# A change to a kernel

A Trainium2 kernel in Tile. Each change is traced through the code before it is run; then its result is given, and at the end why.

## The inputs

From the reference program:

~~~python
kernel_name = 'mk_recurrent_d1_jaxref_r2_63b9a3'
_drawn_inputs = setup_inputs
def setup_inputs(seed: int=0):
    np.random.seed(seed)
    _w = jnp.asarray
    def _L0_attn_setup():
        import jax, jax.numpy as jnp
        import numpy as np
        import math
        B, L, D, N = (8, 2048, 512, 16)
        key = jax.random.key(seed)
        k1, k2, k3, k4, k5, k6 = jax.random.split(key, 6)
        return {'x': jax.random.normal(k1, (B, L, D), dtype=jnp.float32), 'delta': jax.random.normal(k2, (D, N, 1), dtype=jnp.float32), 'alpha': jax.random.normal(k3, (D, N, 1), dtype=jnp.float32), 'beta': jax.random.normal(k4, (D, N, 1), dtype=jnp.float32), 'gamma': jax.random.normal(k5, (D, N), dtype=jnp.float32), 'omega': jax.random.normal(k6, (D,), dtype=jnp.float32)}
    _L0_attn_in = _L0_attn_setup()
    def _L0_ffn_setup():
        import jax, jax.numpy as jnp
        import numpy as np
        D_MODEL = 512
        NUM_EXPERTS = 8
        TOP_K = 2
        key = jax.random.key(seed)
        ks = jax.random.split(key, 5)
        scale = 1.0 / np.sqrt(D_MODEL)
        x = jax.random.normal(ks[0], (4, 1024, D_MODEL), dtype=jnp.float32)
        We = jax.random.uniform(ks[1], (NUM_EXPERTS, D_MODEL, D_MODEL), jnp.float32, -scale, scale)
        be = jax.random.uniform(ks[2], (NUM_EXPERTS, D_MODEL), jnp.float32, -scale, scale)
        Wg = jax.random.uniform(ks[3], (NUM_EXPERTS, D_MODEL), jnp.float32, -scale, scale)
        bg = jax.random.uniform(ks[4], (NUM_EXPERTS,), jnp.float32, -scale, scale)
        return {'x': x, 'We': We, 'be': be, 'Wg': Wg, 'bg': bg}
    _L0_ffn_in = _L0_ffn_setup()
    _d = {'L0_attn_x': _L0_attn_in['x'], 'L0_attn_delta': _L0_attn_in['delta'], 'L0_attn_alpha': _L0_attn_in['alpha'], 'L0_attn_beta': _L0_attn_in['beta'], 'L0_attn_gamma': _L0_attn_in['gamma'], 'L0_attn_omega': _L0_attn_in['omega'], 'L0_ffn_We': _L0_ffn_in['We'], 'L0_ffn_be': _L0_ffn_in['be'], 'L0_ffn_Wg': _L0_ffn_in['Wg'], 'L0_ffn_bg': _L0_ffn_in['bg']}
    _x0 = _d['L0_attn_x']
    _d['L0_attn_x'] = jax.random.normal(jax.random.fold_in(jax.random.key(seed), 1), (2, 4096, 512), dtype=_x0.dtype)
    del _x0
    return _d
def setup_inputs(seed=0):
    import zlib
    import numpy as np
    out = dict(_drawn_inputs(seed))
    spreads = {}
    factors = {'L0_ffn_be': 4.592}
    for name, (base, spread) in spreads.items():
        noise = np.random.default_rng([zlib.crc32(name.encode()), seed]).standard_normal(out[name].shape)
        drawn = base * np.exp(spread * noise) if base else spread * noise
        out[name] = jnp.asarray(drawn.astype(out[name].dtype))
    for name, factor in factors.items():
        out[name] = (out[name] * factor).astype(out[name].dtype)
    return out
~~~

## The kernel

This version passes the check below. Parts that the changes do not touch are left out, as marked.

~~~python
from contextlib import ExitStack
import concourse.bass as bass
import concourse.tile as tile
from concourse import mybir
from concourse.masks import make_identity
from concourse._compat import with_exitstack
FP = mybir.dt.float32
BF = mybir.dt.bfloat16
U32 = mybir.dt.uint32
I32 = mybir.dt.int32
AF = mybir.ActivationFunctionType
ALU = mybir.AluOpType
AX = mybir.AxisListType
P = 128
EPS = 1e-5
SX = 4
DOUBLED = 2
TO_ACT = (1, 2)
IL = 2
AHEAD = 7
READY = 5
TURNED = 3
TABLES = 8
BEHIND = 2
EARLY = 2
NOWHERE = float(1 << 20)
class InOrder:
    def __init__(self, tc):
        self.tc = tc
        self.last = {}
        self.info = mybir.DependencyInfo(
            mybir.DependencyClass.NoSync, mybir.DependencyReason.SCHED_ONLY
        )
        for name in ("tensor", "vector", "scalar", "gpsimd", "sync"):
            setattr(self, name, InOrderEngine(self, getattr(tc.nc, name)))
    def follow(self, made):
        before = self.last.get(made.ins.engine)
        if before is not None:
            self.tc.add_manual_dep(made.ins, before.name, self.info, reason="in order")
        self.last[made.ins.engine] = made.ins
        return made
class InOrderEngine:
    def __init__(self, order, engine):
        self.order = order
        self.engine = engine
    def __getattr__(self, name):
        make = getattr(self.engine, name)
        return lambda *args, **kwargs: self.order.follow(make(*args, **kwargs))
@with_exitstack
def tile_ssm_then_moe(
# ... lines 51 to 60 left out
    out: bass.AP,
    n_batch: int,
):
    nc = tc.nc
    C, _, D = x_rev.shape
    T = C * P
    NE = w_e.shape[0]
    KD = D // P
    N = params.shape[2] * P // D
    GD = P // N
    G = D // GD
    CB = C // n_batch
    NT = C + NE - 1
    QD = D // 4
    GQ = QD // GD
    NR = 4
    NP = GD // NR
    NS = 4
    TB = 6
    H = P // 2
    NB2 = n_batch // 2
    PSUM = bass.MemoryType.PSUM
    const = ctx.enter_context(tc.tile_pool(name="const", bufs=1))
    dram = ctx.enter_context(tc.tile_pool(name="dram", bufs=1, space=bass.MemoryType.DRAM))
    k_dram = dram.tile([D // IL, 2 * H * IL], FP)
    s_dram = dram.tile([T, D + SX], FP)
    yx_dram = dram.tile([T, 2 * D], FP)
    ident = const.tile([P, P], FP)
    x_idx = [const.tile([P, NT], U32, name=f"x_idx{r}") for r in range(2)]
    o_idx = [const.tile([P, NT], U32, name=f"o_idx{r}") for r in range(2)]
    e_idx = [const.tile([P, NT], I32, name=f"e_idx{r}") for r in range(2)]
    eps = const.tile([P, 1], FP)
    lo = const.tile([P, 2, C], BF)
    hi = const.tile([P, 2, C], BF)
    iota_s = const.tile([P, P], BF)
    token = const.tile([P, C, 2], BF)
    io = InOrder(tc)
    make_identity(io, ident)
    sm = const.tile([P, 6, 12], FP)
    io.gpsimd.memset(eps, EPS)
    big = const.tile([P, 5, QD * C], FP)
    def bc(ap, *shape):
        return ap.to_broadcast(list(shape))
    w_sb = big[:, 1:3, :].rearrange("p i (e k d) -> p (i e) k d", k=KD, d=D)
    be_sb = big[:, 4, 0 : NE * D].rearrange("p (e d) -> p e d", d=D)
    spare = {4: NE * D, 3: 0, 0: 0}
    def buffers(n, region, width):
        at = spare[region]
        spare[region] = at + n * width
        assert spare[region] <= QD * C
        return [big[:, region, at + i * width : at + (i + 1) * width] for i in range(n)]
    FIRST = AHEAD + 1
# ... lines 113 to 120 left out
    def gather(to, of, idx):
        io.gpsimd.indirect_dma_start(
            out=to, out_offset=None, in_=of,
            in_offset=bass.IndirectOffsetOnAxis(ap=idx, axis=0),
        )
    puts = []
    def scatter(to, r, j, of):
        put = io.gpsimd.indirect_dma_start(
            out=to, out_offset=bass.IndirectOffsetOnAxis(ap=o_idx[r][:, j : j + 1], axis=0),
            in_=of, in_offset=None, bounds_check=T - 1, oob_is_err=False,
        )
        for before in puts:
            tc.declare_no_dep(
                put.ins, before.ins, reason="each token has one slot: other rows"
            )
        puts.append(put)
    held_e = {}
    def experts_of(r, j, engine):
        n = 4
        key = (r, j // n, engine)
        if key not in held_e:
            j0 = j // n * n
            j1 = min(j0 + n, NT)
            _, held_e[key] = nc.values_load_multi_w_load_instructions(
                e_idx[r][0:1, j0:j1], engines=[engine], min_val=0, max_val=NE - 1,
                skip_runtime_bounds_check_because="a count of NE - 1 comparisons",
            )
        return held_e[key][j % n]
    work_list = [(r, j) for r in range(2) for j in range(NT)]
    def x_of(i):
        r, j = work_list[i]
        if r == 1 and j < FIRST:
            return x_b[j]
        return yx_b[i % len(yx_b)][:, D : 2 * D]
    def fetch(i):
        r, j = work_list[i]
        if r == 0 or j < FIRST:
            gather(x_of(i), x, x_idx[r][:, j : j + 1])
        if r == 1:
            gather(sg_b[j % len(sg_b)], s_dram[:, :], x_idx[r][:, j : j + 1])
    def fetch_first(i):
        r, j = work_list[i]
        gather(yx_b[i % len(yx_b)], yx_dram[:, :], x_idx[r][:, j : j + 1])
    def mean_of(i):
        m = sm[:, i % 6, :]
        io.vector.bn_stats(m[:, 0:6], x_of(i))
        io.vector.bn_aggr(m[:, 6:8], m[:, 0:6])
        io.scalar.activation(m[:, 8:9], m[:, 7:8], AF.Sqrt, bias=eps)
    def normalise(i):
# ... lines 170 to 183 left out
        )
    def turn(i, pt):
        xn = xn_b[i % len(xn_b)]
        for k in range(KD):
            io.tensor.transpose(pt[:, k, :], xn[:, k * P : (k + 1) * P], ident)
        io.scalar.copy(xnT_b[i % len(xnT_b)], pt.rearrange("p k t -> p (k t)"))
    def expert(i, pe):
        r, j = work_list[i]
        e = experts_of(r, j, mybir.EngineType.PE)
        xnT = xnT_b[i % len(xnT_b)]
        for k in range(KD):
            io.tensor.matmul(
                pe, xnT[:, k * P : (k + 1) * P],
                w_sb[:, bass.ds(e, 1), k, :].rearrange("p e d -> p (e d)"),
                start=k == 0, stop=k == KD - 1,
            )
    def bias_of(i):
        r, j = work_list[i]
        e = experts_of(r, j, mybir.EngineType.DVE)
        return be_sb[:, bass.ds(e, 1), :].rearrange("p e d -> p (e d)")
    def weights_of(i):
        sg = sg_b[work_list[i][1] % len(sg_b)]
        return sg[:, D : D + 1], sg[:, D + 1 : D + 2]
    def end_first(i, pe):
        r, j = work_list[i]
        yx = yx_b[i % len(yx_b)]
        io.vector.tensor_add(yx[:, 0:D], pe, bias_of(i))
        scatter(yx_dram[:, :], r, j, yx)
    def take_first(i):
        w1, w2 = weights_of(i)
        io.scalar.activation(
            y_b[i % len(y_b)], yx_b[i % len(yx_b)][:, 0:D], AF.Copy, scale=w1
        )
    def add_bias(i):
        w1, w2 = weights_of(i)
        y = y_b[i % len(y_b)]
        io.vector.scalar_tensor_tensor(y, bias_of(i), w2, y, ALU.mult, ALU.add)
    def add_expert(i, pe):
        w1, w2 = weights_of(i)
        y = y_b[i % len(y_b)]
        io.vector.scalar_tensor_tensor(y, pe, w2, y, ALU.mult, ALU.add)
        io.scalar.activation(g_b[i % len(g_b)], y, AF.Silu)
    def put_out(i):
        r, j = work_list[i]
        g, o = g_b[i % len(g_b)], o_b[i % len(o_b)]
        io.vector.tensor_mul(g, g, sg_b[j % len(sg_b)][:, 0:D])
        io.vector.tensor_add(o, g, yx_b[i % len(yx_b)][:, D : 2 * D])
        scatter(out, r, j, o)
    tabs, made = {}, []
    BC = 4
    NM = C // BC
    def make(r, b, buffers_of):
        cs = slice(b * BC, (b + 1) * BC)
        at, hot, val = buffers_of(b)
# ... lines 238 to 250 left out
    def put(table):
        r, b, at, val = made.pop(0)
        if b == 0:
            tabs[r] = table.tile([P, 2, NT], FP, tag="rt", name=f"tab{r}")
        for j in range(BC):
            c = b * BC + j
            io.tensor.matmul(
                tabs[r].rearrange("p f j -> p (f j)"), at[:, j, :],
                val[:, j].rearrange("p f j -> p (f j)"), start=c == 0, stop=c == C - 1,
            )
    def table_end(r, ef):
        ts = tabs[r]
        row, none = ef[:, 0, :], ef[:, 1, :]
        io.vector.tensor_copy(none, ts[:, 1, :])
        io.vector.scalar_tensor_tensor(row, ts[:, 0, :], float(H), none, ALU.mult, ALU.add)
        io.vector.tensor_scalar(x_idx[r], row, float(-H), 0.0, ALU.add, ALU.max)
        io.vector.tensor_scalar(none, ts[:, 0, :], 0.0, NOWHERE + H, ALU.is_equal, ALU.mult)
        io.vector.scalar_tensor_tensor(o_idx[r], row, float(-H), none, ALU.add, ALU.add)
    with ExitStack() as ab:
        abc = ab.enter_context(tc.tile_pool(name="ab_const", bufs=1))
        xn = big[:, 0:4, :].rearrange("p i (d c) -> p (i d) c", c=C)
        xs = [big[:, i, :].rearrange("p (d c) -> p d c", c=C) for i in range(4)]
        steps = abc.tile([P, P + 1], FP)
        assert 2 * CB == C and NP * n_batch <= NE
        mask = abc.tile([P, NE, C], BF)
        carry = mask[:, 0 : NP * n_batch]
        lnq = abc.tile([P, G], FP)
        q_half = abc.tile([P, G], FP)
        coef_p = abc.tile([P, G, NP], FP)
        stats = abc.tile([P, C, 4], FP)
        gate_b = abc.tile([P, NE], FP)
        flip = abc.tile([P, P], FP)
        logits = abc.tile([P, C, NE], FP)
        toep_b = abc.tile([P, TB, GD, H], FP)
        came_b = abc.tile([P, NS * NP * 2 * C], FP)
        came = came_b.rearrange("p (i d s c) -> p i d s c", i=NS, d=NP, s=2)
        work = ab.enter_context(tc.tile_pool(name="ab_work", bufs=2))
        ps_w = ab.enter_context(tc.tile_pool(name="ps_w", bufs=1, space=PSUM))
        ps_y = ab.enter_context(tc.tile_pool(name="ps_y", bufs=NR + 2, space=PSUM))
        ps_r = ab.enter_context(tc.tile_pool(name="ps_r", bufs=1, space=PSUM))
        iota_e = abc.tile([P, NE], FP)
        iota_f = abc.tile([P, NT], FP)
        tri = abc.tile([P, P], BF)
        ones = abc.tile([P, P], BF)
        def toep_of(g, half):
            return toep_b[half * H : (half + 1) * H, g % TB].rearrange("p h t -> p (h t)")
        def load_toep(g):
            src = k_dram[g * GD // IL : (g + 1) * GD // IL, 0:H]
            io.sync.dma_start(
                out=toep_of(g, g % 2).rearrange("p (h t) -> p h t", h=GD // IL),
                in_=bass.AP(
                    src.tensor, src.offset, [[IL, H], [2 * H * IL, GD // IL], [1, H * IL]]
                ),
            )
            return toep_b[:, g % TB].rearrange("p h t -> p (h t)").rearrange(
                "p (h t i) -> p h i t", i=IL, t=H
            )
        def double_toep(g):
            copy = io.scalar.copy if g % NS in TO_ACT else io.gpsimd.tensor_copy
            copy(toep_of(g, 1 - g % 2), toep_of(g, g % 2))
        def powers_of(u):
            powers = work.tile([P, NS, P + 1], FP, tag="powers")
            for i in range(NS):
                g = u * NS + i
                io.scalar.activation(powers[:, i, :], steps, AF.Exp, scale=lnq[:, g : g + 1])
            return powers
        def decay_of(u, n):
            g = u * NS + 2 * n
            decay = work.tile([P, 2, NP * 2 * C], FP, tag="decay")
            for i in range(2):
                io.scalar.activation(
                    decay[:, i, :], carry.rearrange("p s c -> p (s c)"), AF.Copy,
                    scale=q_half[:, g + i : g + i + 1],
                )
            return decay
        def turn_powers(u, powers):
            pw = ps_w.tile([P, NS, P], FP, tag="hw", name="pw")
            for i in range(NS):
                io.tensor.transpose(pw[:, i, :], powers[:, i, 0:P], ident)
            w = work.tile([P, NS, P], FP, tag="w", bufs=1)
            io.scalar.copy(w, pw)
            return w
        def by_seq(ap):
            return ap.rearrange("p i d (b c) -> p (i d) b c", b=NB2)
        def states(u, w):
            gs = slice(u * NS, (u + 1) * NS)
            for s in range(2):
                half = slice(s * H, (s + 1) * H)
                ph = ps_y.tile([P, NS, NP, C], FP, tag="py", name="ph")
                for i in range(NS):
                    g = u * NS + i
                    for r in range(NR):
                        at = g % GQ * GD + r * NP
                        io.tensor.matmul(
                            ph[32 * r : 32 * r + 32, i, :, :], w[half, i, 32 * r : 32 * r + 32],
                            xs[g // GQ][half, at : at + NP, :], start=True, stop=True,
                        )
                io.vector.tensor_mul(
                    by_seq(came[:, :, :, s])[:, :, :, 1:], by_seq(ph)[:, :, :, : C // NB2 - 1],
                    bc(
                        coef_p[:, gs, :].rearrange("p g d -> p (g d)").unsqueeze(2).unsqueeze(3),
                        P, NS * NP, NB2, C // NB2 - 1,
                    ),
                )
        def scan(n, decay):
            two = came[:, 2 * n : 2 * n + 2].rearrange("p i d s c -> p (i d s c)")
            io.vector.tensor_tensor_scan(
                two, decay.rearrange("p i k -> p (i k)"), two, 0.0, ALU.mult, ALU.add
            )
        def banks():
            return [ps_y.tile([P, NS, NP, C], FP, tag="py", name=f"py{r}") for r in range(NR)]
        def from_states(u, pys, powers):
            for i in range(NS):
                for s in range(2):
                    for r in range(NR):
                        rows = slice(32 * r, 32 * r + 32)
                        io.tensor.matmul(
                            pys[r][s * H : (s + 1) * H, i], powers[rows, i, H + 1 : P + 1],
                            came[rows, i, :, s], start=False, stop=False,
                        )
        def from_chunks(u, i, pys, toep):
            g = u * NS + i
            for r in range(NR):
                for d in range(NP):
                    ch = r * NP + d
                    for s in range(2):
                        half = slice(s * H, (s + 1) * H)
                        io.tensor.matmul(
                            pys[r][half, i, d, :], toep[half, ch // IL, ch % IL],
                            xs[g // GQ][half, g % GQ * GD + ch, :],
                            start=i == 0 and d == 0, stop=i == NS - 1 and d == NP - 1,
                        )
        def outputs_end(u, sq, pys):
            to = sq.rearrange("p c (s i r d) -> p s r i d c", i=NS, r=NR, d=NP)
            for r in range(NR):
                copy = io.vector.tensor_copy if r == 1 else io.scalar.copy
                copy(
                    to[:, u * NS % GQ // NS, r].rearrange("p i d c -> p c i d"),
                    pys[r].rearrange("p i d c -> p c i d"),
                )
        with ExitStack() as ph0:
            su = ph0.enter_context(tc.tile_pool(name="setup", bufs=1))
            xtp = ph0.enter_context(tc.tile_pool(name="xnT", bufs=2))
            LC = 4
            NQ = C // LC
            NX = 4
# ... lines 397 to 400 left out
            def load(q):
                io.sync.dma_start(
                    out=xt_b[q % NX], in_=x_rev[q * LC : (q + 1) * LC].rearrange("c p d -> p c d")
                )
            par = su.tile([P, 4, G], FP)
            om = su.tile([P, KD], FP)
            wg_sb = su.tile([P, KD, 32], FP)
# ... lines 408 to 420 left out
            own = su.tile([P, GD], FP)
# ... lines 422 to 435 left out
            pa = su.tile([P, 2, G], FP)
            q = su.tile([P, G], FP)
            coef = su.tile([P, G], FP)
# ... lines 439 to 442 left out
            def stats_of(q):
                st = xtp.tile([P, LC, 6], FP, tag="st")
                for i in range(LC):
                    io.vector.bn_stats(st[:, i, :], xt_b[q % NX][:, i, :])
                    io.vector.bn_aggr(stats[:, q * LC + i, 2:4], st[:, i, :])
            KT = D // IL // P
            NB = 4 * IL
# ... lines 450 to 480 left out
            k_ps = ps_r.tile([P, KT, IL, H], FP, tag="rt", name="k_ps")
# ... lines 482 to 499 left out
            own_p = su.tile([P, NP], FP)
# ... lines 501 to 506 left out
            def kernel_out():
                io.vector.tensor_copy(kp[:, :, :, H - 1 : 2 * H - 1], k_ps)
                io.vector.tensor_add(
                    kp[:, :, :, H - 1], kp[:, :, :, H - 1],
                    om.rearrange("p (k i) -> p k i", i=IL),
                )
                io.sync.dma_start(
                    out=k_dram.rearrange("(k p) m -> p k m", p=P),
                    in_=kp_flat.rearrange("p (k m) -> p k m", k=KT),
                )
            def root(q):
                rstd = stats[:, q * LC : (q + 1) * LC, 3]
                io.scalar.activation(rstd, rstd, AF.Sqrt, bias=eps)
            def rest(q):
                mean, rstd = (stats[:, q * LC : (q + 1) * LC, i] for i in (2, 3))
                io.vector.reciprocal(rstd, rstd)
                io.vector.scalar_tensor_tensor(mean, mean, -1.0, rstd, ALU.mult, ALU.mult)
            def apply(q, i, engine):
                c = q * LC + i
                shift, rstd = stats[:, c, 2:3], stats[:, c, 3:4]
                to, of = xn[:, :, c], xt_b[q % NX][:, i, :]
                if engine is io.scalar:
                    engine.activation(to, of, AF.Identity, bias=shift, scale=rstd)
                else:
                    engine.tensor_scalar(to, of, rstd, shift, ALU.mult, ALU.add)
            def turn_chunk(q, i):
                pt = ps_y.tile([P, KD, P], FP, tag="py", name="pt")
                for k in range(KD):
                    io.tensor.transpose(
                        pt[:, k, :], xn[:, k * P : (k + 1) * P, q * LC + i], ident
                    )
                io.scalar.copy(xt_b[q % NX][:, i, :], pt.rearrange("p k t -> p (k t)"))
            lqs_of = {}
            def gate(q):
                xnT = xt_b[q % NX].rearrange("p c (k t) -> p c k t", k=KD)
                lq = ps_y.tile([P, P], FP, tag="py", name="lq")
                for k in range(KD):
                    for i in range(LC):
                        io.tensor.matmul(
                            lq[32 * i : 32 * i + 32, :], wg_sb[:, k, :], xnT[:, i, k, :],
                            start=k == 0, stop=k == KD - 1,
                        )
                lqs_of[q] = xtp.tile([P, P], FP, tag="lqs", name="lqs")
                io.vector.tensor_copy(lqs_of[q], lq)
            def gate_end(q):
                lt = ps_y.tile([P, LC, 32], FP, tag="py", name="lt")
                io.tensor.transpose(lt.rearrange("p c j -> p (c j)"), lqs_of.pop(q), ident)
                io.vector.tensor_add(
                    logits[:, q * LC : (q + 1) * LC, :], lt[:, :, 0:NE],
                    bc(gate_b.unsqueeze(1), P, LC, NE),
                )
            toeps = {}
            root(0)
            rest(0)
            for q in range(NQ):
                if q + 1 < NQ:
                    stats_of(q + 1)
                apply(q, 0, io.scalar)
                for i in range(1, LC):
                    apply(q, i, io.vector if i == 1 and q in (0, 7, 9, NQ - 1) else io.gpsimd)
                if q == 0:
                    kernel_out()
                if q >= 1:
                    for i in range(LC):
                        turn_chunk(q - 1, i)
                if q >= 2:
                    gate_end(q - 2)
                if q + 1 < NQ:
                    root(q + 1)
                    rest(q + 1)
                if q >= 1:
                    gate(q - 1)
                if q + 3 < NQ:
                    load(q + 3)
                elif q + 3 == NQ:
                    toeps = {g: load_toep(g) for g in range(TB - 1)}
                if q == 3:
                    io.vector.memset(mask, 1.0)
                    io.vector.memset(mask[:, :, 0:1], 0.0)
                    io.vector.memset(
                        came_b.rearrange("p (k b c) -> p k b c", b=n_batch, c=2 * CB)[:, :, :, 0:1],
                        0.0,
                    )
                if q == 5:
                    w = {0: turn_powers(0, powers[0])}
                    decay = {(0, n): decay_of(0, n) for n in range(2)}
                if q == 7:
                    for tile_, pattern, base, cm in (
                        (iota_e, [[1, NE]], -NE, 0), (iota_f, [[1, NT]], 0, 0),
                        (iota_s, [[1, P]], 0, 0), (token[0:H, :, 0], [[1, C]], 1, 0),
                        (token[H:P, :, 0], [[1, C]], C + 1, 0),
                        (token[:, :, 1], [[0, C]], H - 1, -1),
                    ):
                        io.gpsimd.iota(
                            tile_, pattern=pattern, base=base, channel_multiplier=cm,
                            allow_small_or_imprecise_dtypes=True,
                        )
                    later = token[H:P, :, 1]
                    io.gpsimd.tensor_scalar(later, later, float(H), None, ALU.add)
                if q == 9:
                    io.gpsimd.memset(flip, 0.0)
# ... lines 608 to 617 left out
                    )
            for i in range(LC):
                turn_chunk(NQ - 1, i)
            for g in range(DOUBLED):
                double_toep(g)
            states(0, w.pop(0))
            for n in range(2):
                scan(n, decay.pop((0, n)))
                decay[1, n] = decay_of(1, n)
            w[1] = turn_powers(1, powers[1])
            pys0 = banks()
            from_chunks(0, 0, pys0, toeps.pop(0))
            toeps[TB - 1] = load_toep(TB - 1)
            double_toep(DOUBLED)
            gate_end(NQ - 2)
            gate(NQ - 1)
            from_chunks(0, 1, pys0, toeps.pop(1))
            toeps[TB] = load_toep(TB)
            double_toep(DOUBLED + 1)
            gate_end(NQ - 1)
        rt = ab.enter_context(tc.tile_pool(name="route", bufs=1))
        def rtile(name, shape=None, dt=FP):
            return rt.tile(shape or [P, C, NE], dt, name=name)
        te = rtile("te", [P, 4, NE])
        ef = rtile("ef", [P, 2, NT])
        te_i = rtile("te_i", [P, NE], I32)
        tmp = rtile("tmp")
        upto_t = rtile("upto")
        i32 = tmp.rearrange("p c e -> p (c e)").bitcast(I32).rearrange("p (f c) -> p f c", c=C)
        all_e = rtile("all_e", None, BF)
        oh = rtile("oh", None, BF)
        before = rtile("before", None, BF)
        tops = [rtile(f"top{r}", [P, C]) for r in range(2)]
        made_p = ab.enter_context(tc.tile_pool(name="made", bufs=1))
        def top_a(r):
            io.vector.tensor_reduce(tops[r], logits, AX.X, ALU.max)
            io.vector.tensor_tensor(
                oh, logits, bc(tops[r].unsqueeze(2), P, C, NE), ALU.is_equal
            )
        def top_b(r):
            io.vector.scalar_tensor_tensor(
                tmp, oh, -float(NE), bc(iota_e.unsqueeze(1), P, C, NE), ALU.mult, ALU.add
            )
            io.vector.tensor_reduce(lo[:, r, :], tmp, AX.X, ALU.min)
        def top_c(r):
            first = lo[:, r, :]
            io.vector.tensor_scalar(first, first, float(NE), None, ALU.add)
            io.vector.tensor_tensor(
                oh, bc(iota_e.unsqueeze(1), P, C, NE), bc(first.unsqueeze(2), P, C, NE),
                ALU.is_equal,
            )
        def top_d(r):
            if r == 0:
                io.vector.scalar_tensor_tensor(
                    logits, oh, -3.0e38, logits, ALU.mult, ALU.add
                )
            else:
                io.vector.tensor_sub(stats[:, :, 1], tops[1], tops[0])
        def less():
            io.scalar.activation(stats[:, :, 1], stats[:, :, 1], AF.Exp)
        def weights():
            w1, w2 = stats[:, :, 0], stats[:, :, 1]
            io.vector.tensor_scalar(w1, w2, 1.0, None, ALU.add)
            io.vector.reciprocal(w1, w1)
            io.vector.tensor_mul(w2, w1, w2)
        by_e = all_e.rearrange("p c e -> p (c e)").rearrange("p (e c) -> p e c", e=NE)
        upto = upto_t.rearrange("p c e -> p (c e)").rearrange("p (e c) -> p e c", e=NE)
        def count_all(r):
            tot = ps_r.tile([P, C, NE], FP, tag="rt", name=f"tot{r}")
            io.tensor.matmul(
                tot.rearrange("p c e -> p (c e)"), ones, oh.rearrange("p c e -> p (c e)"),
                start=True, stop=True,
            )
            io.scalar.copy(by_e, tot.rearrange("p c e -> p e c"))
        def count_before(r):
            pre = ps_r.tile([P, C, NE], FP, tag="rt", name=f"pre{r}")
            io.tensor.matmul(
                pre.rearrange("p c e -> p (c e)"), tri, oh.rearrange("p c e -> p (c e)"),
                start=True, stop=True,
            )
            io.scalar.copy(before, pre)
        n_t, ends, starts, one = (te[:, i, :] for i in range(4))
        row = ef[:, 0, :]
        def count_a(r):
            io.vector.tensor_tensor_scan(
                upto.rearrange("p e c -> p (e c)"), mask.rearrange("p e c -> p (e c)"),
                by_e.rearrange("p e c -> p (e c)"), 0.0, ALU.mult, ALU.add,
            )
            io.vector.tensor_scalar(te_i, upto[:, :, C - 1], float(P - 1), None, ALU.add)
            io.vector.tensor_scalar(te_i, te_i, 7, None, ALU.arith_shift_right)
            io.vector.tensor_copy(n_t, te_i)
            io.vector.memset(one, 1.0)
            io.vector.tensor_tensor_scan(ends, one, n_t, 0.0, ALU.mult, ALU.add)
            io.vector.tensor_sub(starts, ends, n_t)
            io.vector.tensor_scalar(starts, starts, float(P), None, ALU.mult)
        def count_b(r):
            io.vector.tensor_sub(upto, upto, by_e)
            io.vector.tensor_add(upto, upto, bc(starts.unsqueeze(2), P, NE, C))
        def tiles_of(r, es):
            if es[0] == 0:
                io.vector.memset(row, 0.0)
            for e in es:
                io.vector.scalar_tensor_tensor(
                    row, iota_f, ends[:, e : e + 1], row, ALU.is_ge, ALU.add
                )
            if es[-1] == NE - 2:
                io.vector.tensor_copy(e_idx[r], row)
        def place_a(r):
            io.vector.tensor_add(tmp, before, upto.rearrange("p e c -> p c e"))
            io.vector.tensor_mul(tmp, tmp, oh)
        def place_b(r):
            slot, slot_f = i32[:, 0, :], tops[1 - r]
            io.vector.tensor_reduce(slot_f, tmp, AX.X, ALU.add)
            io.vector.tensor_copy(slot, slot_f)
            io.vector.tensor_scalar(i32[:, 1, :], slot, 127, None, ALU.bitwise_and)
            io.vector.tensor_copy(lo[:, r, :], i32[:, 1, :])
            io.vector.tensor_scalar(i32[:, 1, :], slot, 7, None, ALU.arith_shift_right)
            io.vector.tensor_copy(hi[:, r, :], i32[:, 1, :])
        made_t = [
            (
                made_p.tile([P, BC, P], BF, name="at"),
                made_p.tile([P, BC, NT], BF, name="hot"),
                made_p.tile([P, BC, 2, NT], BF, name="val"),
# ... lines 741 to 750 left out
        def made_in(b):
            return made_t[b % 2]
        def keep_stats():
            ps = ps_w.tile([P, C, SX], FP, tag="hw", name="ps_stats")
            io.tensor.matmul(
                ps.rearrange("p c v -> p (c v)"), flip, stats.rearrange("p c v -> p (c v)"),
                start=True, stop=True,
            )
            io.scalar.copy(stats, ps)
            for s in range(2):
                half = slice(s * H, (s + 1) * H)
                io.sync.dma_start(out=s_rows[s][:, :, D : D + SX], in_=stats[half])
        s_rows = s_dram.rearrange("(s c t) v -> s t c v", s=2, t=H)
        w_all = big[:, 1:3, :].rearrange("p i (e k d) -> p (i e) k d", k=KD, d=D)
        def load_expert(e, half):
            ks = slice(half * KD // 2, (half + 1) * KD // 2)
            io.sync.dma_start(
                out=w_all[:, e, ks], in_=w_e[e].rearrange("(k p) h -> p k h", p=P)[:, ks]
            )
        def load_bias(e):
            io.sync.dma_start(out=be_sb[:, e, :], in_=b_e[:, e, :].to_broadcast([P, D]))
        def turn_early(i):
            turn(i, ps_y.tile([P, KD, P], FP, tag="py", name="pt"))
        NC = 16
        def sq_of(qi):
            return big[:, (4, 0, 4, 0)[qi], :].rearrange("p (c d) -> p c d", d=QD)
        def store(qi, part):
            h, n = part % 2, part // 2
            cs = slice(n * C * 2 // NC, (n + 1) * C * 2 // NC)
            io.sync.dma_start(
                out=s_rows[h][:, cs, D * qi // 4 : D * (qi + 1) // 4],
                in_=sq_of(qi)[h * H : (h + 1) * H, cs],
            )
        between = {}
        def at(n, f, *args):
            between.setdefault(n, []).append((f, args))
        parts = (
            (top_a,), (top_b,), (top_c,), (top_d,), (count_all,), (count_a,), (count_before,),
            (count_b,), (place_a,), (place_b,), (tiles_of, range(NE // 2)),
            (tiles_of, range(NE // 2, NE - 1)),
        )
        for r, ns in enumerate(((2, 4, 6, 6, 8, 8, 9, 10, 11, 12, 15, 15),
                                (12, 14, 14, 16, 52, 52, 53, 54, 55, 56, 58, 59))):
            for n, (part, *more) in zip(ns, parts):
                at(n, part, r, *more)
        at(17, less)
        at(19, weights)
        at(20, keep_stats)
        for b in range(NM):
            n = 18 + 2 * b
            at(n, make, 0, b, made_in)
            n += 2 if n % NS == 0 else 3
            at(n, put, ps_r)
        at(n, table_end, 0, ef)
        for part in range(NC):
            for qi in range(2):
                at(GQ * (qi + 1) + part, store, qi, part)
        for n, part in zip((0, 2, 4, 6, 7, 8, 9, 10), (12, 13, 14, 15, 8, 9, 10, 11)):
            at(GQ * 3 + n, store, 2, part)
        for e in range(NE):
            for half in range(2):
                n = 2 * e + half
                at(GQ * 2 + 1 + 2 * n, load_expert, e, half)
        for i in range(EARLY):
            at(G - 6, fetch, i)
            at(G - 4 + i, mean_of, i)
            at(G - 3 + i, normalise, i)
            at(G - 1, turn_early, i)
        first_of_group = (put, count_all, count_before)
        NU = G // NS
        for u in range(NU):
            pys = banks() if u else pys0
            late = 0 if u else 1
            for i in range(2 * late, NS):
                g = u * NS + i
                if g + TB - 1 < G:
                    toeps[g + TB - 1] = load_toep(g + TB - 1)
                if i == 1 + late:
                    from_states(u, pys, powers.pop(u))
                    if u + 2 < NU:
                        powers[u + 2] = powers_of(u + 2)
                    if u + 1 < NU:
                        states(u + 1, w.pop(u + 1))
                        for n in range(2):
                            scan(n, decay.pop((u + 1, n)))
                todo = between.pop(g, [])
                for f, args in todo:
                    if f in first_of_group:
                        f(*args)
                if i == 3 and u + 2 < NU:
                    for n in range(2):
                        decay[u + 2, n] = decay_of(u + 2, n)
                    w[u + 2] = turn_powers(u + 2, powers[u + 2])
                from_chunks(u, i, pys, toeps.pop(g))
                if g + DOUBLED < G and i < 3:
                    double_toep(g + DOUBLED)
                for f, args in todo:
                    if f not in first_of_group:
                        f(*args)
            outputs_end(u, sq_of(u * NS // GQ), pys)
            if g + DOUBLED < G:
                double_toep(g + DOUBLED)
        assert not between, between
        for part in range(NC // 2):
            store(2, part)
        for e in range(NE):
            load_bias(e)
        for part in range(NC):
            store(3, part)
    with ExitStack() as cc:
        mp = cc.enter_context(tc.tile_pool(name="more", bufs=1))
        ps_t = cc.enter_context(tc.tile_pool(name="ps_t2", bufs=2, space=PSUM))
        ps_e = cc.enter_context(tc.tile_pool(name="ps_e", bufs=5, space=PSUM))
        ps_tab = cc.enter_context(tc.tile_pool(name="ps_tab", bufs=1, space=PSUM))
        def more(n, width, name):
            return [mp.tile([P, width], FP, name=f"{name}{i}") for i in range(n)]
# ... lines 867 to 874 left out
        ready, turned, ended, held = EARLY, EARLY, 0, {}
        def make_ready(upto, before_ends):
            nonlocal ready
            for i in range(ready, min(upto, n - 1) + 1):
                if before_ends:
                    if i < NT:
                        mean_of(i)
                else:
                    normalise(i)
                    ready = i + 1
        def made_in_spare(b):
            low, high = (buf.bitcast(BF) for buf in (y_b[b % 2], g_b[b % 2]))
            return [
                low[:, 0 : BC * P].rearrange("p (c t) -> p c t", c=BC),
                low[:, BC * P : BC * (P + NT)].rearrange("p (c t) -> p c t", c=BC),
                high[:, 0 : BC * 2 * NT].rearrange("p (c f t) -> p c f t", c=BC, f=2),
            ]
# ... lines 892 to 894 left out
        for i in range(n + 1):
# ... lines 896 to 919 left out
            for what in ("turn", "expert") if i >= EARLY else ("expert", "turn"):
                if what == "turn":
                    for ii in range(turned, min(i + 2 + (i >= 4), n - 1) + 1):
                        turn(ii, ps_t.tile([P, KD, P], FP, name="pt"))
                        turned = ii + 1
                elif i < n:
                    held[i] = ps_e.tile([P, D], FP, tag="pe", name="pe")
# ... lines 927 to 943 left out
):
# ... lines 945 to 948 left out
    B, L, D = x.shape
    N = np.asarray(L0_attn_gamma).shape[-1]
    NE = np.asarray(L0_ffn_We).shape[0]
    C, KD = B * L // P, D // P
    def by_state(a):
        return np.asarray(a).reshape(D * N // P, P).T
# ... lines 955 to 972 left out
    args = [
        nc.dram_tensor(k, a.shape, mybir.dt.from_np(a.dtype), kind="ExternalInput").ap()
        for k, a in arrays.items()
    ]
    args.append(nc.dram_tensor("out_0", (C * P, D), FP, kind="ExternalOutput").ap())
# ... lines 978 to 982 left out
~~~

## The check

Each version is built for the chip and then run in the instruction-level simulator with its race detector on. The run must end, and the outputs must be finite and agree with the reference within bounds. A version can fail by a data race, a semaphore race, a deadlock, NaN or inf, wrong values, a read of memory that it has not written, or a refusal by the build. The simulator fills memory that was never written with NaN and refuses most reads of bytes that still belong to an earlier tile. Tile gives a tile its slot at its first write; tiles of one tag take their slots in the order in which the code first writes them, while other ready work may be reordered; a deadlock over slots is found when the kernel is built.

## Change 1, to the kernel above

~~~diff
--- before.py
+++ after.py
@@ -70,7 +70,7 @@
     GD = P // N
     G = D // GD
     CB = C // n_batch
-    NT = C + NE - 1
+    NT = C + NE - 2
     QD = D // 4
     GQ = QD // GD
     NR = 4
@@ -271,9 +271,9 @@
         xn = big[:, 0:4, :].rearrange("p i (d c) -> p (i d) c", c=C)
         xs = [big[:, i, :].rearrange("p (d c) -> p d c", c=C) for i in range(4)]
         steps = abc.tile([P, P + 1], FP)
-        assert 2 * CB == C and NP * n_batch <= NE
+        assert 2 * CB == C and NP * NB2 <= NE
         mask = abc.tile([P, NE, C], BF)
-        carry = mask[:, 0 : NP * n_batch]
+        carry = mask[:, 0:NP]
         lnq = abc.tile([P, G], FP)
         q_half = abc.tile([P, G], FP)
         coef_p = abc.tile([P, G, NP], FP)
@@ -282,16 +282,24 @@
         flip = abc.tile([P, P], FP)
         logits = abc.tile([P, C, NE], FP)
         toep_b = abc.tile([P, TB, GD, H], FP)
-        came_b = abc.tile([P, NS * NP * 2 * C], FP)
-        came = came_b.rearrange("p (i d s c) -> p i d s c", i=NS, d=NP, s=2)
+        came_b = abc.tile([P, 2 * NS * NP * C], FP)
+        came = came_b.rearrange("p (s i d c) -> p s i d c", s=2, i=NS, d=NP)
         work = ab.enter_context(tc.tile_pool(name="ab_work", bufs=2))
         ps_w = ab.enter_context(tc.tile_pool(name="ps_w", bufs=1, space=PSUM))
-        ps_y = ab.enter_context(tc.tile_pool(name="ps_y", bufs=NR + 2, space=PSUM))
+        ps_y = ab.enter_context(tc.tile_pool(name="ps_y", bufs=1, space=PSUM))
         ps_r = ab.enter_context(tc.tile_pool(name="ps_r", bufs=1, space=PSUM))
         iota_e = abc.tile([P, NE], FP)
         iota_f = abc.tile([P, NT], FP)
         tri = abc.tile([P, P], BF)
         ones = abc.tile([P, P], BF)
+        NK = NR + 2
+        taken = 0
+        def bank(shape, name, n=None):
+            nonlocal taken
+            if n is None:
+                n = taken
+                taken += 1
+            return ps_y.tile(shape, FP, tag=f"py{n % NK}", name=name)
         def toep_of(g, half):
             return toep_b[half * H : (half + 1) * H, g % TB].rearrange("p h t -> p (h t)")
         def load_toep(g):
@@ -314,13 +322,13 @@
                 g = u * NS + i
                 io.scalar.activation(powers[:, i, :], steps, AF.Exp, scale=lnq[:, g : g + 1])
             return powers
-        def decay_of(u, n):
-            g = u * NS + 2 * n
-            decay = work.tile([P, 2, NP * 2 * C], FP, tag="decay")
-            for i in range(2):
+        def decay_of(u):
+            decay = work.tile([P, NS, NP * C], FP, tag="decay")
+            for i in range(NS):
+                g = u * NS + i
                 io.scalar.activation(
-                    decay[:, i, :], carry.rearrange("p s c -> p (s c)"), AF.Copy,
-                    scale=q_half[:, g + i : g + i + 1],
+                    decay[:, i, :], carry.rearrange("p d c -> p (d c)"), AF.Copy,
+                    scale=q_half[:, g : g + 1],
                 )
             return decay
         def turn_powers(u, powers):
@@ -332,33 +340,31 @@
             return w
         def by_seq(ap):
             return ap.rearrange("p i d (b c) -> p (i d) b c", b=NB2)
-        def states(u, w):
+        def states(u, w, s, decay):
             gs = slice(u * NS, (u + 1) * NS)
-            for s in range(2):
-                half = slice(s * H, (s + 1) * H)
-                ph = ps_y.tile([P, NS, NP, C], FP, tag="py", name="ph")
-                for i in range(NS):
-                    g = u * NS + i
-                    for r in range(NR):
-                        at = g % GQ * GD + r * NP
-                        io.tensor.matmul(
-                            ph[32 * r : 32 * r + 32, i, :, :], w[half, i, 32 * r : 32 * r + 32],
-                            xs[g // GQ][half, at : at + NP, :], start=True, stop=True,
-                        )
-                io.vector.tensor_mul(
-                    by_seq(came[:, :, :, s])[:, :, :, 1:], by_seq(ph)[:, :, :, : C // NB2 - 1],
-                    bc(
-                        coef_p[:, gs, :].rearrange("p g d -> p (g d)").unsqueeze(2).unsqueeze(3),
-                        P, NS * NP, NB2, C // NB2 - 1,
-                    ),
-                )
-        def scan(n, decay):
-            two = came[:, 2 * n : 2 * n + 2].rearrange("p i d s c -> p (i d s c)")
+            half = slice(s * H, (s + 1) * H)
+            ph = bank([P, NS, NP, C], "ph", u * NR + s)
+            for i in range(NS):
+                g = u * NS + i
+                for r in range(NR):
+                    at = g % GQ * GD + r * NP
+                    io.tensor.matmul(
+                        ph[32 * r : 32 * r + 32, i, :, :], w[half, i, 32 * r : 32 * r + 32],
+                        xs[g // GQ][half, at : at + NP, :], start=True, stop=True,
+                    )
+            io.vector.tensor_mul(
+                by_seq(came[:, s])[:, :, :, 1:], by_seq(ph)[:, :, :, : C // NB2 - 1],
+                bc(
+                    coef_p[:, gs, :].rearrange("p g d -> p (g d)").unsqueeze(2).unsqueeze(3),
+                    P, NS * NP, NB2, C // NB2 - 1,
+                ),
+            )
+            all_s = came[:, s].rearrange("p i d c -> p (i d c)")
             io.vector.tensor_tensor_scan(
-                two, decay.rearrange("p i k -> p (i k)"), two, 0.0, ALU.mult, ALU.add
-            )
-        def banks():
-            return [ps_y.tile([P, NS, NP, C], FP, tag="py", name=f"py{r}") for r in range(NR)]
+                all_s, decay.rearrange("p i k -> p (i k)"), all_s, 0.0, ALU.mult, ALU.add
+            )
+        def banks(u):
+            return [bank([P, NS, NP, C], f"py{r}", u * NR + r) for r in range(NR)]
         def from_states(u, pys, powers):
             for i in range(NS):
                 for s in range(2):
@@ -366,7 +372,7 @@
                         rows = slice(32 * r, 32 * r + 32)
                         io.tensor.matmul(
                             pys[r][s * H : (s + 1) * H, i], powers[rows, i, H + 1 : P + 1],
-                            came[rows, i, :, s], start=False, stop=False,
+                            came[rows, s, i], start=False, stop=False,
                         )
         def from_chunks(u, i, pys, toep):
             g = u * NS + i
@@ -530,16 +536,16 @@
                 else:
                     engine.tensor_scalar(to, of, rstd, shift, ALU.mult, ALU.add)
             def turn_chunk(q, i):
-                pt = ps_y.tile([P, KD, P], FP, tag="py", name="pt")
+                pt = bank([P, KD, P], "pt")
                 for k in range(KD):
                     io.tensor.transpose(
                         pt[:, k, :], xn[:, k * P : (k + 1) * P, q * LC + i], ident
                     )
                 io.scalar.copy(xt_b[q % NX][:, i, :], pt.rearrange("p k t -> p (k t)"))
             lqs_of = {}
-            def gate(q):
+            def gate(q, n=None):
                 xnT = xt_b[q % NX].rearrange("p c (k t) -> p c k t", k=KD)
-                lq = ps_y.tile([P, P], FP, tag="py", name="lq")
+                lq = bank([P, P], "lq", n)
                 for k in range(KD):
                     for i in range(LC):
                         io.tensor.matmul(
@@ -548,8 +554,8 @@
                         )
                 lqs_of[q] = xtp.tile([P, P], FP, tag="lqs", name="lqs")
                 io.vector.tensor_copy(lqs_of[q], lq)
-            def gate_end(q):
-                lt = ps_y.tile([P, LC, 32], FP, tag="py", name="lt")
+            def gate_end(q, n=None):
+                lt = bank([P, LC, 32], "lt", n)
                 io.tensor.transpose(lt.rearrange("p c j -> p (c j)"), lqs_of.pop(q), ident)
                 io.vector.tensor_add(
                     logits[:, q * LC : (q + 1) * LC, :], lt[:, :, 0:NE],
@@ -589,7 +595,7 @@
                     )
                 if q == 5:
                     w = {0: turn_powers(0, powers[0])}
-                    decay = {(0, n): decay_of(0, n) for n in range(2)}
+                    decay = {0: decay_of(0)}
                 if q == 7:
                     for tile_, pattern, base, cm in (
                         (iota_e, [[1, NE]], -NE, 0), (iota_f, [[1, NT]], 0, 0),
@@ -620,21 +626,20 @@
                 turn_chunk(NQ - 1, i)
             for g in range(DOUBLED):
                 double_toep(g)
-            states(0, w.pop(0))
-            for n in range(2):
-                scan(n, decay.pop((0, n)))
-                decay[1, n] = decay_of(1, n)
+            for half in range(2):
+                states(0, w[0], half, decay[0])
+            decay[1] = decay_of(1)
             w[1] = turn_powers(1, powers[1])
-            pys0 = banks()
+            pys0 = banks(0)
             from_chunks(0, 0, pys0, toeps.pop(0))
             toeps[TB - 1] = load_toep(TB - 1)
             double_toep(DOUBLED)
-            gate_end(NQ - 2)
-            gate(NQ - 1)
+            gate_end(NQ - 2, NR)
+            gate(NQ - 1, NR + 1)
             from_chunks(0, 1, pys0, toeps.pop(1))
             toeps[TB] = load_toep(TB)
             double_toep(DOUBLED + 1)
-            gate_end(NQ - 1)
+            gate_end(NQ - 1, NR)
         rt = ab.enter_context(tc.tile_pool(name="route", bufs=1))
         def rtile(name, shape=None, dt=FP):
             return rt.tile(shape or [P, C, NE], dt, name=name)
@@ -659,13 +664,23 @@
                 tmp, oh, -float(NE), bc(iota_e.unsqueeze(1), P, C, NE), ALU.mult, ALU.add
             )
             io.vector.tensor_reduce(lo[:, r, :], tmp, AX.X, ALU.min)
+        def hot(r):
+            io.vector.tensor_tensor(
+                oh, bc(iota_e.unsqueeze(1), P, C, NE), bc(lo[:, r, :].unsqueeze(2), P, C, NE),
+                ALU.is_equal,
+            )
         def top_c(r):
             first = lo[:, r, :]
             io.vector.tensor_scalar(first, first, float(NE), None, ALU.add)
-            io.vector.tensor_tensor(
-                oh, bc(iota_e.unsqueeze(1), P, C, NE), bc(first.unsqueeze(2), P, C, NE),
-                ALU.is_equal,
-            )
+            if r == 0:
+                hot(0)
+        def by_number():
+            first, second, swap = lo[:, 0, :], lo[:, 1, :], stats[:, :, 0]
+            io.vector.tensor_tensor(swap, first, second, ALU.is_gt)
+            io.vector.tensor_tensor(hi[:, 1, :], first, second, ALU.max)
+            io.vector.tensor_tensor(first, first, second, ALU.min)
+            io.vector.tensor_copy(second, hi[:, 1, :])
+            hot(0)
         def top_d(r):
             if r == 0:
                 io.vector.scalar_tensor_tensor(
@@ -677,9 +692,14 @@
             io.scalar.activation(stats[:, :, 1], stats[:, :, 1], AF.Exp)
         def weights():
             w1, w2 = stats[:, :, 0], stats[:, :, 1]
-            io.vector.tensor_scalar(w1, w2, 1.0, None, ALU.add)
-            io.vector.reciprocal(w1, w1)
-            io.vector.tensor_mul(w2, w1, w2)
+            best, more = tops
+            io.vector.tensor_scalar(best, w2, 1.0, None, ALU.add)
+            io.vector.reciprocal(best, best)
+            io.vector.tensor_mul(w2, best, w2)
+            io.vector.tensor_sub(more, w2, best)
+            io.vector.tensor_mul(more, more, w1)
+            io.vector.tensor_add(w1, best, more)
+            io.vector.tensor_sub(w2, w2, more)
         by_e = all_e.rearrange("p c e -> p (c e)").rearrange("p (e c) -> p e c", e=NE)
         upto = upto_t.rearrange("p c e -> p (c e)").rearrange("p (e c) -> p e c", e=NE)
         def count_all(r):
@@ -770,7 +790,7 @@
         def load_bias(e):
             io.sync.dma_start(out=be_sb[:, e, :], in_=b_e[:, e, :].to_broadcast([P, D]))
         def turn_early(i):
-            turn(i, ps_y.tile([P, KD, P], FP, tag="py", name="pt"))
+            turn(i, bank([P, KD, P], "pt", G + i))
         NC = 16
         def sq_of(qi):
             return big[:, (4, 0, 4, 0)[qi], :].rearrange("p (c d) -> p c d", d=QD)
@@ -784,22 +804,21 @@
         between = {}
         def at(n, f, *args):
             between.setdefault(n, []).append((f, args))
-        parts = (
-            (top_a,), (top_b,), (top_c,), (top_d,), (count_all,), (count_a,), (count_before,),
-            (count_b,), (place_a,), (place_b,), (tiles_of, range(NE // 2)),
-            (tiles_of, range(NE // 2, NE - 1)),
-        )
-        for r, ns in enumerate(((2, 4, 6, 6, 8, 8, 9, 10, 11, 12, 15, 15),
-                                (12, 14, 14, 16, 52, 52, 53, 54, 55, 56, 58, 59))):
-            for n, (part, *more) in zip(ns, parts):
-                at(n, part, r, *more)
-        at(17, less)
-        at(19, weights)
-        at(20, keep_stats)
+        for n, part, *more in (
+            (2, top_a, 0), (4, top_b, 0), (4, top_c, 0), (5, top_d, 0), (5, top_a, 1),
+            (8, top_b, 1), (8, top_c, 1), (8, top_d, 1), (8, by_number), (9, count_all, 0),
+            (9, count_a, 0), (9, less), (10, count_before, 0), (12, count_b, 0), (12, weights),
+            (12, place_a, 0), (13, place_b, 0), (13, hot, 1), (14, keep_stats),
+            (16, tiles_of, 0, range(NE // 2)), (17, tiles_of, 0, range(NE // 2, NE - 1)),
+            (53, count_all, 1), (53, count_a, 1), (54, count_before, 1), (54, count_b, 1),
+            (56, place_a, 1), (57, place_b, 1), (57, tiles_of, 1, range(NE // 2)),
+            (60, tiles_of, 1, range(NE // 2, NE - 1)),
+        ):
+            at(n, part, *more)
         for b in range(NM):
-            n = 18 + 2 * b
+            n = 20 + b // 2 * NS + b % 2
             at(n, make, 0, b, made_in)
-            n += 2 if n % NS == 0 else 3
+            n += 3
             at(n, put, ps_r)
         at(n, table_end, 0, ef)
         for part in range(NC):
@@ -819,7 +838,7 @@
         first_of_group = (put, count_all, count_before)
         NU = G // NS
         for u in range(NU):
-            pys = banks() if u else pys0
+            pys = banks(u) if u else pys0
             late = 0 if u else 1
             for i in range(2 * late, NS):
                 g = u * NS + i
@@ -829,18 +848,17 @@
                     from_states(u, pys, powers.pop(u))
                     if u + 2 < NU:
                         powers[u + 2] = powers_of(u + 2)
-                    if u + 1 < NU:
-                        states(u + 1, w.pop(u + 1))
-                        for n in range(2):
-                            scan(n, decay.pop((u + 1, n)))
                 todo = between.pop(g, [])
                 for f, args in todo:
                     if f in first_of_group:
                         f(*args)
-                if i == 3 and u + 2 < NU:
-                    for n in range(2):
-                        decay[u + 2, n] = decay_of(u + 2, n)
-                    w[u + 2] = turn_powers(u + 2, powers[u + 2])
+                if i >= 2 and u + 1 < NU:
+                    states(u + 1, w[u + 1], i - 2, decay[u + 1])
+                if u + 2 < NU:
+                    if i == 2:
+                        decay[u + 2] = decay_of(u + 2)
+                    elif i == 3:
+                        w[u + 2] = turn_powers(u + 2, powers[u + 2])
                 from_chunks(u, i, pys, toeps.pop(g))
                 if g + DOUBLED < G and i < 3:
                     double_toep(g + DOUBLED)
~~~

### Trace

1. The hunks, in order.
 - `NT = C + NE - 2`: width of `x_idx`, `o_idx`, `e_idx`, `ef`, `iota_f`, `hot`, `val`, `tabs`, and half the length of `work_list`.
 - `carry = mask[:, 0:NP]`, with its assert.
 - `came` becomes `(s i d c)`, the same 1024 floats.
 - `ps_y` goes from one tag with 6 buffers to tags `py0`..`py5` with 1 each, through `bank`.
 - `decay_of(u)`: one tile `[P, NS, NP*C]` per `u`.
 - `states` takes one half and holds its scan; `banks(u)` names its banks.
 - `from_states` reads `came[rows, s, i]`.
 - `turn_chunk`, `gate`, `gate_end`, `turn_early` use `bank`.
 - The prologue has two `states` calls, and `decay[1]` after them.
 - `hot`, `by_number` and a longer `weights`: the rounds are now ordered by expert number.
 - A new table of `at` places; the group loop moves `states` and `decay_of`.

2. Sizes: T=8192, C=64, NE=8, GD=8, G=64, NP=2, NR=4, NS=4, NB2=1, NU=16, NT=70. Can one round need 71 tiles? Over m experts in use, the sum of ceil(n/128) is at most 64+m-1. `by_number` leaves the min in `lo[:, 0]` and the max in `lo[:, 1]`. The two picks differ, because `top_d(0)` adds -3e38 at the first pick. Round 0 therefore never has expert 7 and round 1 never expert 0: m is at most 7, giving 70. The width fits exactly.

3. `tiles_of` with an absent expert: in round 1 `n_t[0]`=0, `ends[0]`=0, and `iota_f >= 0` puts every tile at expert 1 or above. In round 0, tiles after the end get 7, a valid index. `experts_of` takes 68 and 69 as its last load, through `min(j0 + n, NT)`. In `made_in_spare`, `BC * (P + NT)` is now 792 bf16, smaller than before.

4. The values of `lo`. `iota_e` is e-8. `top_b` gives e-16 at the pick through `oh * -8 + iota_e` and a min; `top_c` adds 8, giving e-8. `hot` compares that with `iota_e`, which is right, and small integers are exact in bf16. Does `top_d(0)` at 5 see its one-hot? `top_c(0)` at 4 calls `hot(0)`. `top_a(1)` at 5 then rewrites `oh`, and `top_b(1)` at 8 reads that. `top_c(1)` leaves `oh` alone, and `by_number` sets it to the min expert by `hot(0)`.

5. In `by_number`, `first` is overwritten by the min, and the max has to come from it too. The max goes to `hi[:, 1, :]` first, and the copy into `second` is last. `swap` in `stats[:, :, 0]` reads both before either changes. `hi[:, 1]` has no earlier content to keep; `place_b(1)` fills it at 57.

6. Weights. `top_d(1)` at 8 writes top1-top0, `less` at 9 takes the exponential, `weights` at 12. With swap=1, more = w2-best, so w1 = w2 and w2 = best; with 0 nothing moves. Round 0 takes w1 through `take_first` and round 1 takes w2 through `add_expert`, matching min and max experts. `tops` as scratch: its last reader was `top_d(1)` at 8, and `place_b(0)` writes `tops[1]` at 13, later. `keep_stats` at 14 follows all four columns' writes.

7. Life of `oh`: `count_all(0)` at 9, `count_before(0)` at 10, `place_a(0)` at 12, then `hot(1)` at 13. `lo[:, 1]` still holds the max number then, because `place_b(0)` rewrites only `lo[:, 0]`. `oh` then waits for `count_all(1)` at 53. `tmp` is free by `place_a(1)` at 56. `ends` is read by `tiles_of(0)` at 16 and 17, before `count_a(1)` at 53. `row` in `ef` is rewritten by `table_end` at 52, after `e_idx[0]` was copied at 17, and is reset at 57 for round 1.

8. Table pieces: `make` b=0 at 20, 1 at 21, 2 at 24, 15 at 49; `put` at 23, 24, 27 and 52. Buffer 0 is reused by `make(2)` at 24, after `put(0)` at 23. Buffer 1 is reused at 25, after 24. The slot `rt`: `tab0` is first written at 23, after `pre0` at 10, and read by `table_end` at 52; `tot1` comes at 53. At 52 `put` is in `first_of_group`, `table_end` is not, so the order holds. `fetch` at 58 finds `x_idx[0]`. The body of `make` is partly left out; its visible arguments keep their meaning.

9. Banks. `ps_y` has 6 tags of one bank, `ps_w` one and `ps_r` one: 8, the count the Trainium skill gives per partition. A `[P,4,2,64]` fp32 tile is 2048 bytes, exactly one. A hidden `ps_y` use with the old tag would make nine; the printed lines show none.

10. Does a tag get a new tile while an older one is needed?
 - `pys(u)` has 4u..4u+3 mod 6 and `ph(u+1)` 4u+4, 4u+5: disjoint.
 - `pys(1)` is 4,5,0,1: 4 and 5 were `ph(1)`, read by the multiplies; 0 and 1 were `pys0[0..1]`, emptied by `outputs_end(0)`.
 - u=7: `pys` 4,5,0,1, `ph(8)` 2,3, `pys(8)` 2,3,4,5.
 - u=15: `pys` 0..3, and `turn_early` gets 64 and 65, so 4 and 5.
 - Prologue: `ph(0)` 0,1, then `pys0` 0..3; `lt` 4, `lq` 5, `lt` 4, then `ph(1)` 4,5.
 - Setup tiles are each read right after they are filled, so a cycle of six comes round to a finished tile. The in-order edges follow that same order, and no cycle forms.

11. `decay` has 2 buffers. At u=0, i=2, `states(1, ..., 0)` reads `decay[1]`, then `decay_of(2)` takes the slot of `decay[0]`, last read in the prologue. At i=3 `decay[1]` is still held; it is released before `decay_of(3)` at u=1, i=2. `w` has 1 buffer: `states(u+1, ..., 1)` comes first at i=3, and `turn_powers(u+2)` after it. `powers[u+2]` is made at i=1 (i=2 for u=0), before its transpose. Keeping entries in the dict adds no access.

12. `came`: `from_states(u)` reads both halves at i=1 (i=2 for u=0), and `states(u+1)` overwrites at i=2 and 3; for u=0 the call stands earlier in the same trip. The memset views 64-float runs (`c=2 * CB`) and zeroes each first element; the new layout's innermost c is 64, so that is c=0 of every (s,i,d). `carry` has a zero at c=0 of each d, so each scan restarts with 0*state+0. The multiplier for i is `q_half[:, g]` over 128 elements, matching `(i d c)`. `coef_p` flattened is 8, matching `NS * NP`. Who writes `mask` before `decay_of(0)`? The q==3 memsets; the use is at q==5.

13. Legality: `came[rows, s, i]` starts on 32-row groups as before and is now contiguous, 128 columns. The scan and multiply are VectorE; `ph` is the multiply's only PSUM input, as the Trainium skill's one-PSUM-tensor rule asks. The start flags in `from_chunks` are unchanged, with each `pys` bank alone in its slot, so no other group's first matmul clears its bits. Names: `taken` is local to the kernel function, so `nonlocal` resolves; `hot` inside `make` is its own local name.

14. Every key in the table lies in 2..63, so `assert not between` holds. `states` moved later still reads `xs` regions before `load_expert` is traced into them: region 2 is loaded from 49 on, while `states(12)` already uses `xs[3]`.

15. No fault was found. The riskiest change is `NT` at 70, closed by the min and max in `by_number`; next is the rotation of single banks, closed by `u * NR + r` against `u * NR + s`. What stays open is hidden use of `ps_y` and the left-out main loop. The forecast is a pass.

Verdict before the run: it passes the check (chance of passing: 87 in 100).

### Result

The version passed the check. It also gave the right result on a Trainium2 chip.

## Why change 1 passed

A near version deadlocked:

~~~text
DeadlockException: Deadlock detected!
Tile tot1_3828 (needed by I-3829, InstMatmult from kernel.py::48) is waiting for a slot of tag 'rt' of pool 'ps_r' (bufs=1); all of that tag's slots are held by tab0_2467.
If the tiles on a line above must be live at the same time, raise bufs= for their tag or give some of them another tag.
  line 996, in kernel: with tile.TileContext(nc) as tc:
~~~

From that version to this one:

~~~diff
--- before.py
+++ after.py
@@ -811,5 +811,5 @@
             (12, place_a, 0), (13, place_b, 0), (13, hot, 1), (14, keep_stats),
             (16, tiles_of, 0, range(NE // 2)), (17, tiles_of, 0, range(NE // 2, NE - 1)),
-            (52, count_all, 1), (52, count_a, 1), (53, count_before, 1), (53, count_b, 1),
+            (53, count_all, 1), (53, count_a, 1), (54, count_before, 1), (54, count_b, 1),
             (56, place_a, 1), (57, place_b, 1), (57, tiles_of, 1, range(NE // 2)),
             (60, tiles_of, 1, range(NE // 2, NE - 1)),
~~~

The tightest place is tag `rt` of `ps_r`, one slot, shared by `tab0`, `tot1` and `pre1`. Change 1 moves the last `put` to 52: b=15 is made at 20+28+1=49, plus 3, and `table_end` is also registered at 52. In the kernel before the change the last `put` and `table_end` stood at 50 (18+30=48, plus 2), so `count_all` of round 1 at 52 came two places later.

The line that keeps it right is `(53, count_all, 1)`. The near version differs only in 52 and 53 against 53 and 54, and its message says `tot1_3828` waits for the slot held by `tab0_2467`.

At 52 the table entry was registered before the `put`, and both are in `first_of_group`. So `count_all` issues before `put` b=15, and `table_end` comes later still. `InOrder` chains the TensorE instructions: the `tot1` matmul waits for the release of `tab0`, which needs `put` and `table_end`, and `put` waits behind that matmul.

The deciding rule, one slot released only after the last access to its tile, comes from the code (`bufs=1`, `InOrder`) and the message. At 53 `table_end` is already traced. The other accesses pass by the run.

The trace in hindsight. Step 8 decided it: it recounted the last `put` at 52, set `table_end` in the same place and `tot1` at 53, and found that order to hold. The near version's message confirms exactly that slot. Step 15 ranked `NT` and the rotating banks as riskiest; the near run shows the `rt` slot has a margin of one place. The pass settles the open doubts of step 9 (hidden use of `ps_y`) and step 8 (the partly left-out `make`) as far as this run goes. Step 10's setup tiles come from `turn_chunk`, `gate` and `gate_end`, whose fills and reads are printed.

To carry over. When a schedule table is retimed, list for each one-slot tag the last access of the old tile and the first write of the next, including the order inside one place, where `first_of_group` entries run before the rest.
